# A change to a kernel

A Trainium2 kernel in raw Bass. Each change is traced through the code before it is run; then its result is given, and at the end why.

## The inputs

From the reference program:

~~~python
kernel_name = 'mk_gnn_preln_d1_gnn_r8_d8cb73'
_drawn_inputs = setup_inputs
def setup_inputs(seed: int=0):
    np.random.seed(seed)
    _w = jnp.asarray
    def _rec_inputs():
        import jax
        import jax.numpy as jnp
        _gk = jax.random.key(seed)
        x = -0.0001006 + 1 * jax.random.normal(jax.random.fold_in(_gk, 1), (12500, 48), jnp.float32)
        src = jax.random.randint(jax.random.fold_in(_gk, 2), (400000,), 0, 12500, jnp.int32)
        dst = jnp.minimum((12500 * jax.random.uniform(jax.random.fold_in(_gk, 3), (400000,)) ** 2.0).astype(jnp.int32), 99999)
        _o = jnp.argsort(dst, stable=True)
        src = src[_o]
        dst = dst[_o]
        edge_attr_32 = 0.000189758 + 1.00013 * jax.random.normal(jax.random.fold_in(_gk, 11), (400000, 32), jnp.float32)
        return (x, src, dst, edge_attr_32)
    x, src, dst, edge_attr_32 = _rec_inputs()
    def _L0_gnn_setup():
        import jax, jax.numpy as jnp
        import numpy as np
        N_NODES = 12500
        key = jax.random.key(seed)
        k1, k2, k3, k4, k5, k6 = jax.random.split(key, 6)
        node_dim, edge_dim, hidden = (48, 32, 128)
        E = 200000
        x = jax.random.normal(k1, (N_NODES, node_dim), dtype=jnp.float32)
        edge_index = jax.random.randint(k2, (2, E), 0, N_NODES, dtype=jnp.int64)
        edge_attr = jax.random.normal(k3, (E, edge_dim), dtype=jnp.float32)
        in_dim = 2 * node_dim + edge_dim
        s1 = 1.0 / np.sqrt(in_dim)
        s2 = 1.0 / np.sqrt(hidden)
        W1 = jax.random.uniform(k4, (in_dim, hidden), minval=-s1, maxval=s1, dtype=jnp.float32)
        b1 = jax.random.uniform(k5, (hidden,), minval=-s1, maxval=s1, dtype=jnp.float32)
        W2 = jax.random.uniform(k6, (hidden, node_dim), minval=-s2, maxval=s2, dtype=jnp.float32)
        b2 = jnp.zeros((node_dim,), dtype=jnp.float32)
        return {'x': x, 'edge_index': edge_index, 'edge_attr': edge_attr, 'W1': W1, 'b1': b1, 'W2': W2, 'b2': b2}
    _L0_gnn_all = _L0_gnn_setup()
    _L0_gnn_in = {k: v for k, v in _L0_gnn_all.items() if k in ('W1', 'b1', 'W2', 'b2')}
    del _L0_gnn_all
    return {'x': x, 'src': src, 'dst': dst, 'edge_attr_32': edge_attr_32, 'L0_gnn_W1': _L0_gnn_in['W1'], 'L0_gnn_b1': _L0_gnn_in['b1'], 'L0_gnn_W2': _L0_gnn_in['W2'], 'L0_gnn_b2': _L0_gnn_in['b2']}
def setup_inputs(seed=0):
    import zlib
    import numpy as np
    out = dict(_drawn_inputs(seed))
    spreads = {'L0_gnn_b2': (0.0, 0.1)}
    factors = {}
    for name, (base, spread) in spreads.items():
        noise = np.random.default_rng([zlib.crc32(name.encode()), seed]).standard_normal(out[name].shape)
        drawn = base * np.exp(spread * noise) if base else spread * noise
        out[name] = jnp.asarray(drawn.astype(out[name].dtype))
    for name, factor in factors.items():
        out[name] = (out[name] * factor).astype(out[name].dtype)
    return out
~~~

## The kernel

This version passes the check below. Parts that the changes do not touch are left out, as marked.

~~~python
from contextlib import ExitStack
import concourse.bass as bass
from concourse import mybir
F32 = mybir.dt.float32
I32 = mybir.dt.int32
F32R = mybir.dt.float32r
ALU = mybir.AluOpType
ACT = mybir.ActivationFunctionType
AX = mybir.AxisListType
ds = bass.ds
P = 128
BANK = 512
TILES = 4
SLOTS = 4
WIN = 48
EPS = 1e-5
PAD_NODE = 64
PERIOD = 8
BLOCKS = 10
PARTS = 10
RUN_COLS = 5
HT_SLOTS = 4
def gnn(nc, x_main, x_last, x_t, src_t, src_p, dst_t, dst_n, edge_t, w1, b1, w2, b2, out_t):
    feat, n_nodes = x_t.shape
# ... lines 25 to 27 left out
    e_cols = TILES * P
    groups = n_tiles // TILES
    true_tiles = n_tiles - 3
    n_edges = true_tiles * P
    cycles = (groups + 1) // (PERIOD + 1)
    items = cycles - 1
    fetched = cycles * PERIOD
    p_cols = items * e_cols // P
    span = BLOCKS * P
    split = 2 * feat
    runs = TILES * PARTS // RUN_COLS
    full = n_nodes // P
    last = n_nodes - full * P
    node_tiles = full + 1
    padded = node_tiles * P
    chunk_tiles, units = 14, 7
    chunks = node_tiles // chunk_tiles
    e_row = 64
    k_rows = e_row + edge_feat
    h_rows = 2 * feat + 1
# ... lines 48 to 53 stand in the diff
    assert chunks * chunk_tiles == node_tiles and chunk_tiles == 2 * units
# ... lines 55 to 61 stand in the diff
    key_row = nc.dram_tensor("key_row", [P, p_cols], F32).ap()
    base_row = nc.dram_tensor("base_row", [1, groups], F32).ap()
    ctx = ExitStack()
    with ctx:
        def sb(name, shape, dt=F32):
            return ctx.enter_context(nc.sbuf_tensor(name, shape, dt))
        def sem(name):
            return ctx.enter_context(nc.semaphore(name))
# ... lines 70 to 72 left out
        dst_rel = sb("dst_rel", [P, n_tiles])
        gath = sb("gath", [P, SLOTS, TILES, hidden])
        lhs = sb("lhs", [k_rows, SLOTS, e_cols])
        rhs = sb("rhs", [k_rows, SLOTS, hidden])
        onehot = sb("onehot", [P, SLOTS, TILES, WIN])
        deg = sb("deg", [WIN, SLOTS])
# ... lines 79 to 84 stand in the diff
        h_tmp = sb("h_tmp", [P, 2, chunk_tiles, feat])
        p_hot_sb = sb("p_hot", [P, 2 * BLOCKS * P], F32R)
        p_h = sb("p_h", [P, TILES, 2, feat], F32R)
        rhs_p = sb("rhs_p", [P, hidden])
        p_b2_deg = sb("p_b2_deg", [P, feat])
# ... lines 90 to 99 left out
        w2_sb = sb("w2_sb", [hidden, feat])
        b2_bc = sb("b2_bc", [P, feat])
        ident = sb("ident", [P, P])
        ones_row = sb("ones_row", [1, P])
        ones_col = sb("ones_col", [P, 1])
        iota_gen = sb("iota_gen", [P, gen_cols])
        iota_part = sb("iota_part", [P, 1])
        base_f = sb("base_f", [1, groups])
        base_i = sb("base_i", [1, groups], I32)
# ... lines 109 to 111 left out
        settled = sb("settled", [1, 1], I32)
        gen_idx = sb("gen_idx", [P, 2], I32)
        gen_dst = sb("gen_dst", [P, 2])
        gen_rel = sb("gen_rel", [P, gen_k])
        gen_off = sb("gen_off", [P, gen_k])
        gen_msg = sb("gen_msg", [P, feat])
        out_sb = nodes[0:feat, 0:n_nodes]
# ... lines 119 to 121 left out
        dst_bc = nodes[e_row:e_row + WIN, win_at:win_at + SLOTS * e_cols].rearrange("p (s c) -> p s c", s=SLOTS)
        first_node = nodes[e_row:e_row + WIN, win_at + SLOTS * e_cols:win_at + SLOTS * e_cols + groups]
        bc_at = win_at + SLOTS * e_cols + groups
        base_bc = nodes[:, bc_at:bc_at + groups]
        p_dst_bc = nodes[e_row:e_row + WIN, 0:e_cols]
        dst_nat = dst_rel[:]
        h_parts = h_tab[:]
        gen_oh = h_tab[:].rearrange("p q f -> p (q f)")[:, 0:gen_k * gen_cols].rearrange("p (k c) -> p k c", k=gen_k)
        x_sb = work[:].rearrange("p (j f) -> p j f", f=feat)
        at = 0
        def part(cols):
            nonlocal at
            at += cols
            assert at <= node_tiles * feat
            return work[:, at - cols:at]
        p_hot = p_hot_sb[:].rearrange("p (b i e) -> p b i e", b=2, i=BLOCKS)
        p_sel = part(2 * PARTS * split).rearrange("p (b j w) -> p b j w", b=2, j=PARTS)
        p_above = part((PARTS + 1) * TILES).rearrange("p (j t) -> p j t", t=TILES)
        p_mask = part(PARTS * TILES).rearrange("p (j t) -> p j t", t=TILES)
        p_key = part(e_cols)
        p_lhs = part(e_cols)
        p_r = part(e_cols).rearrange("p (t h) -> p t h", t=TILES)
        p_onehot = part(TILES * WIN).rearrange("p (t w) -> p t w", t=TILES)
# ... lines 145 to 147 left out
        gen_a = gath[:, 2, 0, :]
        gen_zt = gath[:, 3, 0, :]
        ps = ctx.enter_context(nc.psum_tensor("ps", [P, 8, BANK], F32))
        ps_ab = ps[:, 0:4, :].rearrange("p s (j w) -> p s j w", j=2)
        ps_ht = ps[0:2 * feat, 4:6, 0:2 * P]
# ... lines 153 to 158 stand in the diff
        iota_ps = ps[:, 7, 0:WIN]
        key_iota_ps = ps[:, 7, WIN:WIN + BLOCKS]
        stores = ((0, 3), (3, 7))
        store_of = [k for k, (u0, u1) in enumerate(stores) for _ in range(u0, u1)]
        x_first, x_second, x_rest = sem("x_first"), sem("x_second"), sem("x_rest")
        x_tail, xt_in, pads_zero = sem("x_tail"), sem("xt_in"), sem("pads_zero")
# ... lines 165 to 173 left out
        settled_step, settled_ready = sem("settled_step"), sem("settled_ready")
        stat_step, var_ready, std_ready, rstd_ready = sem("stat_step"), sem("var_ready"), sem("std_ready"), sem("rstd_ready")
        h_ready, h_turned, ht_ready = sem("h_ready"), sem("h_turned"), sem("ht_ready")
# ... lines 177 to 185 left out
        folded, out_added = sem("folded"), sem("out_added")
        out_stored = sem("out_stored")
# ... lines 188 to 190 left out
        key_step, key_stored = sem("key_step"), sem("key_stored")
        hi_ready, lo_ready, wide_zero, w_hi_ready, w_lo_ready = sem("hi_ready"), sem("lo_ready"), sem("wide_zero"), sem("w_hi_ready"), sem("w_lo_ready")
        p_sum_step = sem("p_sum_step")
        p_key_in, p_loaded, p_dst_in = sem("p_key_in"), sem("p_loaded"), sem("p_dst_in")
        p_hot_ready, p_run_done, p_above_ready, p_mask_ready = sem("p_hot_ready"), sem("p_run_done"), sem("p_above_ready"), sem("p_mask_ready")
        p_picked, p_h_ready, p_turned, p_lhs_ready = sem("p_picked"), sem("p_h_ready"), sem("p_turned"), sem("p_lhs_ready")
        p_dst_hot, p_dst_hot_t, p_z_ready, p_r_ready = sem("p_dst_hot"), sem("p_dst_hot_t"), sem("p_z_ready"), sem("p_r_ready")
        p_b2_ready, p_summed, p_copied = sem("p_b2_ready"), sem("p_summed"), sem("p_copied")
        p_folded, p_out_added = sem("p_folded"), sem("p_out_added")
# ... lines 200 to 203 left out
        key_flat = key_row.rearrange("p t -> (p t)").unsqueeze(0)
        def group_of(k, it):
            return k // PERIOD * (PERIOD + 1) + k % PERIOD + it * (PERIOD + 1)
        def fills(k, it):
            return k // SLOTS + 1 + PERIOD // SLOTS * it
        def p_group(c, it):
            return PERIOD + (c + it) * (PERIOD + 1)
        block = ctx.enter_context(nc.Block())
        @block.sync
        def _(sp):
# ... lines 214 to 228 left out
            for s in range(SLOTS):
                sp.dma_start(rhs[e_row:k_rows, s, :], w1[2 * feat:2 * feat + edge_feat, :]).then_inc(we_in, 16)
            sp.dma_start(rhs_p[0:feat, :], w1[feat:2 * feat, :]).then_inc(we_in, 16)
            sp.dma_start(rhs_p[feat:e_row, :], w1[2 * feat:2 * feat + edge_feat // 2, :]).then_inc(we_in, 16)
            sp.dma_start(rhs_p[e_row + WIN:P, :], w1[2 * feat + edge_feat // 2:2 * feat + edge_feat, :]).then_inc(we_in, 16)
            sp.dma_start(w2_sb[:], w2).then_inc(w2_in, 16)
            sp.dma_start(b2_bc[:], b2.partition_broadcast(P)).then_inc(w2_in, 16)
            def load_edges(k, it, first):
                s, g, u = it * PERIOD + k, group_of(k, it), k % SLOTS
                if not first:
                    sp.wait_ge(z_ready, s - SLOTS + 1)
# ... lines 240 to 245 stand in the diff
                    sp.dma_start(base_row, base_f[:]).then_inc(base_stored, 16)
                if c == 3:
                    sp.wait_ge(base_stored, 16)
                    sp.dma_start(base_bc, base_row.partition_broadcast(P)).then_inc(base_spread, 16)
                    sp.wait_ge(dst_float, 1)
# ... lines 251 to 257 left out
                                 ).then_inc(a_stored[k][c % 2], 16)
                if c == 4:
                    sp.wait_ge(key_step, PARTS)
                    sp.dma_start(key_row, key_sb[:, 2, :]).then_inc(key_stored, 16)
                    sp.wait_ge(dst_row_stored, 16)
# ... lines 263 to 277 stand in the diff
                    sp.wait_ge(p_z_ready, n)
                sp.dma_start(p_dst_bc, dst_flat[:, ds(g * e_cols, e_cols)].partition_broadcast(WIN)).then_inc(p_dst_in, 16)
                sp.dma_start(p_lhs[feat:e_row, :], edge_t[0:edge_feat // 2, ds(g * e_cols, e_cols)]).then_inc(p_loaded, 16)
                sp.dma_start(p_lhs[e_row + WIN:P, :], edge_t[edge_feat // 2:edge_feat, ds(g * e_cols, e_cols)]
                             ).then_inc(p_loaded, 16)
                base = sp.value_load(base_i[0:1, ds(g, 1)], min_val=0, max_val=n_nodes - WIN)
                sp.dma_start(rhs_p[e_row:e_row + WIN, :], a_table[ds(base, WIN), :]).then_inc(p_loaded, 16)
            def cycle(c, it, first=False, final=False, more=True):
                for j in range(PERIOD):
                    k = c * PERIOD + j
# ... lines 288 to 300 stand in the diff
            for k in range(SLOTS):
                load_a(k, 0)
            cycle(0, 0, first=True)
            cycle(1, 0)
            with sp.Fori(0, cycles - 4) as it:
# ... lines 306 to 319 stand in the diff
                sp.wait_ge(out_added, fetched)
                sp.wait_ge(p_out_added, items)
                def load_tile(t):
                    sp.dma_start(gen_idx[:, 0:1], src_t[:, ds(t, 1)], allow_slow_non_contiguous=True).then_inc(g_idx_in, 16)
                    sp.dma_start(gen_idx[:, 1:2], dst_t[:, ds(t, 1)], allow_slow_non_contiguous=True).then_inc(g_idx_in, 16)
                    sp.dma_start(lhs[e_row:k_rows, 1, 0:P], edge_t[:, ds(t * P, P)]).then_inc(g_e_in, 16)
                load_tile(0)
                with sp.Fori(1, true_tiles) as t:
                    sp.wait_ge(g_acc, t * rounds)
                    sp.sem_inc(waited)
                    load_tile(t)
                sp.wait_ge(g_acc, true_tiles * rounds)
            with sp.Else():
# ... lines 333 to 343 stand in the diff
            nc.gpsimd.memset(ident[:], 0.0).then_inc(ident_zero, 1)
            pool.wait_ge(ident_zero, 1)
            nc.gpsimd.affine_select(out=ident[:], in_=ident[:], compare_op=ALU.not_equal, fill=1.0, base=0,
                                    pattern=[[-1, P]], channel_multiplier=1).then_inc(ident_ready, 1)
            nc.gpsimd.memset(ones_row[:], 1.0).then_inc(ones_ready, 1)
            nc.gpsimd.memset(ones_col[:], 1.0).then_inc(ones_ready, 1)
            nc.gpsimd.memset(lhs[0:e_row, :, :], 0.0).then_inc(ones_ready, 1)
            nc.gpsimd.memset(rhs[0:e_row, :, :], 0.0).then_inc(ones_ready, 1)
            nc.gpsimd.iota(iota_gen[:], [[1, gen_cols]], base=0, channel_multiplier=0,
                           allow_small_or_imprecise_dtypes=True).then_inc(iota_ready, 1)
            nc.gpsimd.iota(gen_off[:], [[gen_cols, gen_k]], base=0, channel_multiplier=0,
                           allow_small_or_imprecise_dtypes=True).then_inc(iota_ready, 1)
            nc.gpsimd.iota(iota_part[:], [[0, 1]], base=0, channel_multiplier=1,
                           allow_small_or_imprecise_dtypes=True).then_inc(iota_ready, 1)
            nc.gpsimd.iota(key_iota[:], [[P, BLOCKS]], base=0, channel_multiplier=1,
                           allow_small_or_imprecise_dtypes=True).then_inc(iota_ready, 1)
            nc.gpsimd.iota(part_from[:], [[span, PARTS + 1]], base=0, channel_multiplier=0,
                           allow_small_or_imprecise_dtypes=True).then_inc(iota_ready, 1)
            for k in range(len(stores)):
                pool.wait_ge(b_stored[k][0], 16 * ((chunks + 1) // 2))
                pool.wait_ge(b_stored[k][1], 16 * (chunks // 2))
            def gather_group(k, it):
                s, u = it * PERIOD + k, k % SLOTS
                pool.wait_ge(idx_ready, s + 1)
                pool.sem_inc(waited)
                for t in range(TILES):
# ... lines 370 to 372 left out
            with pool.Fori(0, cycles) as it:
                for k in range(PERIOD):
                    gather_group(k, it)
            pool.wait_ge(flag_ready, 1)
            outside = pool.value_load(flag[0:1, 0:1], min_val=0, max_val=n_edges)
            with pool.If(outside > 0):
                pool.wait_ge(summed, fetched)
                with pool.Fori(0, true_tiles) as t:
# ... lines 381 to 389 left out
        def _(act):
# ... lines 391 to 393 left out
            def keep_hi(c):
                act.wait_ge(h_ready, c + 1)
# ... lines 396 to 414 left out
            for c in range(chunks):
                for u in range(units):
                    if u == 1 and c + 1 < chunks:
                        root(c + 1)
                    if u == 3 and c + 1 < chunks:
                        keep_hi(c + 1)
                    if c * units + u + 1 < chunks * units:
                        take_ht(c * units + u + 1)
                    take_ab(c, u)
                    if c == chunks - 1 and u == 0:
                        act.wait_ge(src_in, 32)
                        for s in range(SLOTS):
                            nc.scalar.copy(idx[:, s, :], src_sb[:, s * TILES:(s + 1) * TILES]).then_inc(idx_ready, 1)
# ... lines 428 to 430 left out
            act.wait_ge(w2_in, 32)
            for k in range(len(stores)):
                act.wait_ge(b_stored[k][0], 16 * ((chunks + 1) // 2))
                act.wait_ge(b_stored[k][1], 16 * (chunks // 2))
                act.wait_ge(a_stored[k][0], 16 * ((chunks + 1) // 2))
# ... lines 436 to 442 stand in the diff
                nc.scalar.copy(idx[:, u, :], src_sb[:, ds(g * TILES, TILES)]).then_inc(idx_ready, 1)
            def weigh_b2(k, it):
                s, u = it * PERIOD + k, k % SLOTS
                act.wait_ge(hott_ready, s + 1)
                if k >= 4:
                    act.wait_ge(folded, it * (PERIOD // 2) + k // 2 - 1)
                act.sem_inc(waited)
                r = e_row * (k % 2)
                nc.scalar.activation(b2_deg[r:r + WIN, k // 2 % 2, :], b2_bc[0:WIN, :], ACT.Copy, scale=deg[:, u:u + 1]
                                     ).then_inc(b2_ready, 1)
            def rectify(k, it):
                s, u = it * PERIOD + k, k % SLOTS
# ... lines 455 to 457 left out
            def pick(r, c, it):
# ... lines 459 to 461 left out
                if q == 0 and (t >= 2 or c):
                    act.wait_ge(p_h_ready, n * TILES + t - 1)
# ... lines 464 to 473 left out
            def rectify_p(c, it):
                n = c + it
                if c:
                    act.wait_ge(p_folded, n)
                act.sem_inc(waited)
                nc.scalar.activation(p_b2_deg[e_row:e_row + WIN, :], b2_bc[e_row:e_row + WIN, :], ACT.Copy,
                                     scale=p_deg[e_row:e_row + WIN, :]).then_inc(p_b2_ready, 1)
                act.wait_ge(p_z_ready, n + 1)
                nc.scalar.activation(p_r, ps_p.rearrange("p (t h) -> p t h", t=TILES), ACT.Relu).then_inc(p_r_ready, 1)
            def cycle(c, it, first=False, final=False):
                for j in range(PERIOD):
                    k = c * PERIOD + j
                    if k >= SLOTS:
                        take_idx(k, it)
# ... lines 488 to 493 stand in the diff
                        pick(j - 1, c, it)
                    if j == 4 and not first:
                        keep_p_h(c - 1, it)
                    if j == 6 and not first:
                        rectify_p(c - 1, it)
            cycle(0, 0, first=True)
            cycle(1, 0)
            with act.Fori(0, cycles - 3) as it:
                cycle(2, it)
            cycle(cycles - 1, 0, final=True)
            for k in range(fetched, fetched + 3):
# ... lines 505 to 507 left out
            outside = act.value_load(flag[0:1, 0:1], min_val=0, max_val=n_edges)
            with act.If(outside > 0):
                with act.Fori(0, true_tiles) as t:
# ... lines 511 to 513 left out
                    nc.scalar.copy(gen_zt, ps[:, 1, 0:P]).then_inc(g_rt, 1)
            with act.Else():
                act.nop()
        @block.vector
        def _(dve):
            def stats(c, between=None, aside=None):
                xc = x_sb[:, c * chunk_tiles:(c + 1) * chunk_tiles, :]
                nc.vector.tensor_reduce(stat[:, 0, :], xc, AX.X, ALU.add).then_inc(stat_step, 1)
                if between is not None:
                    split_lo(between)
                dve.wait_ge(stat_step, 4 * c + 1)
                nc.vector.scalar_tensor_tensor(
                    xc, stat[:, 0, :].unsqueeze(2).to_broadcast([P, chunk_tiles, feat]), -1.0 / feat, xc,
                    ALU.mult, ALU.add).then_inc(stat_step, 1)
# ... lines 528 to 530 left out
                nc.vector.tensor_reduce(stat[:, 1, :], sq_sb[:], AX.X, ALU.add).then_inc(stat_step, 1)
                dve.wait_ge(stat_step, 4 * c + 4)
                nc.vector.tensor_scalar(stat[:, 2, :], stat[:, 1, :], 1.0 / feat, EPS, ALU.mult, ALU.add
# ... lines 534 to 537 left out
                if c:
                    dve.wait_ge(h_ready, c)
                nc.vector.reciprocal(stat[:, 4, :], stat[:, 3, :]).then_inc(rstd_ready, 1)
            def write_h(c):
                dve.wait_ge(rstd_ready, c + 1)
                nc.vector.scalar_tensor_tensor(
                    h_tmp[:, c % 2, :, :], x_sb[:, c * chunk_tiles:(c + 1) * chunk_tiles, :], 0.0,
                    stat[:, 4, :].unsqueeze(2).to_broadcast([P, chunk_tiles, feat]),
                    ALU.max, ALU.mult).then_inc(h_ready, 1)
            def split_lo(c):
                part = slice(c * chunk_tiles, (c + 1) * chunk_tiles)
                dve.wait_ge(hi_ready, c + 1)
                nc.vector.tensor_tensor(h_parts[:, part, feat:2 * feat], h_tmp[:, c % 2, :, :],
                                        h_parts[:, part, 0:feat].bitcast(F32), ALU.subtract).then_inc(lo_ready, 1)
            nc.vector.memset(w_raw[:], 0.0).then_inc(pads_zero, 1)
            dve.wait_ge(ident_ready, 1)
            nc.vector.tensor_copy(ident_r[:], ident[:]).then_inc(pads_zero, 1)
# ... lines 555 to 558 left out
            nc.vector.tensor_copy(pair_ident[0:WIN, 0:WIN], ident[0:WIN, 0:WIN]).then_inc(pair_ready, 1)
            nc.vector.tensor_copy(pair_ident[e_row:e_row + WIN, WIN:2 * WIN],
                                  ident[e_row:e_row + WIN, e_row:e_row + WIN]).then_inc(pair_ready, 1)
# ... lines 562 to 572 left out
            def find_bases():
                dve.wait_ge(dst_in, 16)
                firsts = dst_sb[0:1, :].rearrange("p (g t) -> p g t", t=TILES)[:, :, 0]
                nc.vector.tensor_scalar(base_f[:], firsts, float(n_nodes - WIN), None, ALU.min).then_inc(base_ready, 1)
                nc.vector.tensor_scalar(base_i[:], firsts, float(n_nodes - WIN), None, ALU.min).then_inc(base_ready, 1)
# ... lines 578 to 580 left out
            def split_keys():
# ... lines 582 to 589 left out
                nc.vector.scalar_tensor_tensor(key_f, part_f, -float(span), src_f, ALU.mult, ALU.add).then_inc(key_step, 1)
            def find_rel():
# ... lines 592 to 596 left out
                nc.vector.tensor_tensor(
                    dst_rel[:].rearrange("p (g t) -> p g t", t=TILES), dst_sb[:].rearrange("p (g t) -> p g t", t=TILES),
                    base_bc.unsqueeze(2).to_broadcast([P, groups, TILES]), ALU.subtract).then_inc(rel_ready, 1)
# ... lines 600 to 614 left out
            nc.vector.tensor_scalar(late_min[:, 1:2], late_min[:, 0:1], float(front), None, ALU.is_ge
                                    ).then_inc(settled_step, 1)
            dve.wait_ge(cov_summed, 1)
            nc.vector.tensor_scalar(flag[:], ps_cov, -1.0, float(n_edges), ALU.mult, ALU.add
# ... lines 619 to 621 left out
            nc.vector.scalar_tensor_tensor(settled[:], flag[:], 0.0, late_min[:, 1:2], ALU.is_equal, ALU.mult
                                           ).then_inc(settled_ready, 1)
# ... lines 624 to 626 left out
            def make_hot(k, it):
                s, g, u = it * PERIOD + k, group_of(k, it), k % SLOTS
                if k >= SLOTS:
                    dve.wait_ge(summed, s - SLOTS + 1)
                nc.vector.tensor_tensor(
                    onehot[:, u, :, :], iota_ps.unsqueeze(1).to_broadcast([P, TILES, WIN]),
                    dst_rel[:, ds(g * TILES, TILES)].unsqueeze(2).to_broadcast([P, TILES, WIN]),
                    ALU.is_equal).then_inc(hot_ready, 1)
            def make_hot_t(k, it):
                s, g, u = it * PERIOD + k, group_of(k, it), k % SLOTS
# ... lines 637 to 641 left out
                nc.vector.tensor_scalar(lhs[0:WIN, u, :], dst_bc[:, u, :], first_node[:, ds(g, 1)], None,
                                        ALU.is_equal, ALU.add, accum_out=deg[:, u:u + 1]).then_inc(hott_ready, 1)
            def add_z(k, it):
                s, u = it * PERIOD + k, k % SLOTS
                dve.wait_ge(z_ready, s + 1)
                dve.wait_ge(gathered[u], 16 * TILES * fills(k, it))
                z = gath[:, u, :, :].rearrange("p t h -> p (t h)")
                nc.vector.tensor_tensor(z, ps_z[:, k % 2, :], z, ALU.add).then_inc(z_added, 1)
            def copy_sums(k, it):
# ... lines 651 to 666 stand in the diff
                    dve.wait_ge(p_key_in, 16 * (n + 1))
                if t >= 2 or c:
                    dve.wait_ge(p_run_done, n * runs + 2 * (t - 1))
                nc.vector.tensor_tensor(
                    p_hot[:, t % 2, :, :], p_key[:, t * P:(t + 1) * P].unsqueeze(1).to_broadcast([P, BLOCKS, P]),
                    key_iota_ps.unsqueeze(2).to_broadcast([P, BLOCKS, P]), ALU.is_equal).then_inc(p_hot_ready, 1)
            def part_masks(c, it):
# ... lines 674 to 676 left out
                nc.vector.tensor_tensor(
                    p_above, src_sb[:, ds(g * TILES, TILES)].unsqueeze(1).to_broadcast([P, PARTS + 1, TILES]),
                    part_from[:].unsqueeze(2).to_broadcast([P, PARTS + 1, TILES]), ALU.is_ge).then_inc(p_above_ready, 1)
# ... lines 680 to 684 left out
            def sum_picked(t, c, it):
                n = c + it
                done = 3 * (n * TILES + t)
                sel = p_sel[:, t % 2, :, :]
                dve.wait_ge(p_picked, n * runs + 2 * (t + 1))
                nc.vector.tensor_tensor(sel[:, 0:5, :], sel[:, 0:5, :], sel[:, 5:10, :], ALU.add).then_inc(p_sum_step, 1)
                dve.wait_ge(p_sum_step, done + 1)
                nc.vector.tensor_tensor(sel[:, 0:2, :], sel[:, 0:2, :], sel[:, 2:4, :], ALU.add).then_inc(p_sum_step, 1)
                dve.wait_ge(p_sum_step, done + 2)
                nc.vector.tensor_tensor(sel[:, 0, :], sel[:, 0, :], sel[:, 4, :], ALU.add).then_inc(p_sum_step, 1)
# ... lines 695 to 697 left out
                nc.vector.tensor_tensor(p_h[:, t, :, :].rearrange("p s f -> p (s f)"), sel[:, 0, :], sel[:, 1, :], ALU.add
                                        ).then_inc(p_h_ready, 1)
            def dst_hot_p(c, it):
# ... lines 701 to 703 left out
                nc.vector.tensor_tensor(
                    p_onehot, iota_ps.unsqueeze(1).to_broadcast([P, TILES, WIN]),
                    dst_rel[:, ds(g * TILES, TILES)].unsqueeze(2).to_broadcast([P, TILES, WIN]),
                    ALU.is_equal).then_inc(p_dst_hot, 1)
            def dst_hot_t_p(c, it):
# ... lines 709 to 711 left out
                if c:
                    dve.wait_ge(p_z_ready, n)
                    dve.wait_ge(p_b2_ready, n)
                nc.vector.tensor_scalar(p_lhs[e_row:e_row + WIN, :], p_dst_bc, first_node[:, ds(g, 1)], None,
                                        ALU.is_equal, ALU.add, accum_out=p_deg[e_row:e_row + WIN, :]
# ... lines 717 to 737 stand in the diff
                        sum_picked(2, c - 1, it)
                    if j == 1 and not final:
                        key_hot(1, c, it)
                    if j == 2 and not first:
                        sum_picked(3, c - 1, it)
                        dst_hot_t_p(c - 1, it)
                    if j == 3 and not final:
                        key_hot(2, c, it)
                    if j == 4 and not final:
                        sum_picked(0, c, it)
                    if j == 4 and not first:
                        dst_hot_p(c - 1, it)
                    if j == 5 and not final:
                        key_hot(3, c, it)
                    if j == 6 and not final:
# ... lines 753 to 768 stand in the diff
            cycle(0, 0, first=True)
            cycle(1, 0)
            with dve.Fori(0, cycles - 4) as it:
                cycle(2, it)
            cycle(cycles - 2, 0, more=False)
            cycle(cycles - 1, 0, final=True, more=False)
# ... lines 775 to 784 stand in the diff
                    dve.wait_ge(g_idx_in, 32 * (t + 1))
                    nc.vector.tensor_scalar(gen_dst[:, 0:1], inside[:, ds(t, 1)], -1.0, 1.0, ALU.mult, ALU.add
                                            ).then_inc(g_step, 1)
                    dve.wait_ge(g_step, 4 * t + 1)
                    nc.vector.scalar_tensor_tensor(gen_dst[:, 1:2], gen_idx[:, 1:2], 1.0, gen_dst[:, 0:1],
                                                   ALU.add, ALU.mult).then_inc(g_step, 1)
                    dve.wait_ge(g_step, 4 * t + 2)
                    nc.vector.scalar_tensor_tensor(gen_rel[:], gen_dst[:, 1:2].to_broadcast([P, gen_k]), -1.0,
                                                   gen_off[:], ALU.add, ALU.subtract)
                    dve.wait_ge(g_gathered, 32 * (t + 1))
                    dve.wait_ge(g_z, t + 1)
                    nc.vector.tensor_tensor(gen_z, ps[:, 0, 0:hidden], gen_b, ALU.add).then_inc(g_step, 1)
                    dve.wait_ge(g_step, 4 * t + 3)
                    nc.vector.tensor_tensor(gen_z, gen_z, gen_a, ALU.add).then_inc(g_step, 1)
                    dve.wait_ge(g_prod, t + 1)
                    nc.vector.tensor_tensor(gen_msg[:], ps[:, 2, 0:feat], b2_bc[:], ALU.add).then_inc(g_msg, 1)
                    dve.wait_ge(g_step, 4 * t + 4)
                    dve.sem_inc(waited)
                    with dve.Fori(0, rounds) as r:
                        k = t * rounds + r
                        nc.vector.tensor_tensor(gen_oh[:], iota_gen[:].unsqueeze(1).to_broadcast([P, gen_k, gen_cols]),
                                                gen_rel[:].unsqueeze(2).to_broadcast([P, gen_k, gen_cols]),
                                                ALU.is_equal).then_inc(g_hot, 1)
                        dve.wait_ge(g_hot, k + 1)
                        nc.vector.tensor_scalar(gen_rel[:], gen_rel[:], float(gen_k * gen_cols), None, ALU.subtract)
                        dve.wait_ge(g_sum, k + 1)
                        part = out_sb[:, ds(r * (gen_k * gen_cols), gen_k * gen_cols)].rearrange(
                            "p (k n) -> p k n", k=gen_k)
                        nc.vector.tensor_tensor(part, ps[0:feat, 3:3 + gen_k, 0:gen_cols], part, ALU.add).then_inc(g_acc, 1)
                        dve.wait_ge(g_acc, k + 1)
            with dve.Else():
                dve.nop()
        @block.tensor
        def _(pe):
            def turn_h(n):
# ... lines 820 to 823 left out
                for j in range(2):
                    mm = nc.tensor.matmul(ps_ht[:, n % 2, j * P:(j + 1) * P], h_parts[:, 2 * n + j, :], ident_r[:],
                                          start=True, stop=True)
                mm.then_inc(h_turned, 1)
            def products(n):
# ... lines 829 to 831 left out
                for j in range(2):
                    for w in range(2):
                        mm = nc.tensor.matmul(ps_ab[:, n % 4, j, :],
                                              h_t[:, n % HT_SLOTS, j * P:(j + 1) * P],
                                              w_ab[:, w, :, :].rearrange("p t h -> p (t h)"), start=(w == 0), stop=(w == 1))
                mm.then_inc(prod_ready, 1)
# ... lines 838 to 850 left out
            pe.wait_ge(ab_ready, chunks * units)
            def make_z(k, it):
                s, u = it * PERIOD + k, k % SLOTS
                pe.wait_ge(hott_ready, s + 1)
                for t in range(TILES):
                    mm = nc.tensor.matmul(ps_z[:, k % 2, t * P:(t + 1) * P], lhs[:, u, t * P:(t + 1) * P],
                                          rhs[:, u, :], start=True, stop=True)
                mm.then_inc(z_ready, 1)
            def make_sums(k, it):
                s, u = it * PERIOD + k, k % SLOTS
                pe.wait_ge(r_ready, s + 1)
                for t in range(TILES):
                    mm = nc.tensor.matmul(ps_sum[:, k % 2 * WIN:(k % 2 + 1) * WIN], gath[:, u, t, :], onehot[:, u, t, :],
                                          start=(t == 0), stop=(t == TILES - 1))
                mm.then_inc(summed, 1)
            def fold(k, it):
                pe.wait_ge(sums_copied, it * (PERIOD // 2) + k // 2 + 1)
                nc.tensor.matmul(ps_out, w2_sb[:], sums[:], start=True, stop=False)
                nc.tensor.matmul(ps_out, b2_deg[:, k // 2 % 2, :], pair_ident[:], start=False, stop=True
                                 ).then_inc(folded, 1)
            def run_p(r, c, it):
                n, t, q = c + it, r // 2, r % 2
                if r >= 2 or c:
                    pe.wait_ge(p_picked, n * runs + r - 1)
                for i in range(BLOCKS):
                    first = i + RUN_COLS * BLOCKS * q
                    mm = nc.tensor.matmul(
                        ps_run[:, r % 2, :].rearrange("p (j w) -> p j w", j=RUN_COLS), p_hot[:, t % 2, i, :],
                        h_parts[:, first:first + BLOCKS * (RUN_COLS - 1) + 1:BLOCKS, :],
                        start=(i == 0), stop=(i == BLOCKS - 1))
                mm.then_inc(p_run_done, 1)
            def turn_p(c, it):
                pe.wait_ge(p_h_ready, TILES * (c + it + 1))
                for t in range(TILES):
                    for s in range(2):
                        mm = nc.tensor.matmul(ps_p[0:feat, t * P:(t + 1) * P], p_h[:, t, s, :], ident_r[:],
                                              start=(s == 0), stop=(s == 1))
                mm.then_inc(p_turned, 1)
            def make_z_p(c, it):
                pe.wait_ge(p_lhs_ready, c + it + 1)
                for t in range(TILES):
                    mm = nc.tensor.matmul(ps_p[:, t * P:(t + 1) * P], p_lhs[:, t * P:(t + 1) * P], rhs_p[:],
                                          start=True, stop=True)
                mm.then_inc(p_z_ready, 1)
# ... lines 895 to 915 stand in the diff
                        turn_p(c - 1, it)
                    if k >= 1:
# ... lines 918 to 934 stand in the diff
                if k == fetched:
# ... lines 936 to 941 stand in the diff
                pe.wait_ge(p_out_added, items)
                with pe.Fori(0, true_tiles) as t:
                    pe.wait_ge(g_e_in, 16 * (t + 1))
                    pe.sem_inc(waited)
                    nc.tensor.matmul(ps[:, 0, 0:hidden], lhs[e_row:k_rows, 1, 0:P], rhs[e_row:k_rows, 0, :],
                                     start=True, stop=True).then_inc(g_z, 1)
                    pe.wait_ge(g_r, t + 1)
                    nc.tensor.transpose(ps[:, 1, 0:P], gen_z, ident[:]).then_inc(g_turned, 1)
                    pe.wait_ge(g_rt, t + 1)
                    nc.tensor.matmul(ps[:, 2, 0:feat], gen_zt, w2_sb[:], start=True, stop=True).then_inc(g_prod, 1)
                    pe.wait_ge(g_msg, t + 1)
                    pe.sem_inc(waited)
                    with pe.Fori(0, rounds) as r:
                        pe.wait_ge(g_hot, t * rounds + r + 1)
                        for k in range(gen_k):
                            mm = nc.tensor.matmul(ps[0:feat, 3 + k, 0:gen_cols], gen_msg[:], gen_oh[:, k, :].bitcast(F32),
                                                  start=True, stop=True)
                        mm.then_inc(g_sum, 1)
            with pe.Else():
                pe.nop()
_INS = ["x_main", "x_last", "x_t", "src_t", "src_p", "dst_t", "dst_n", "edge_t", "w1", "b1", "w2", "b2"]
def layouts(x, src, dst, edge, w1, b1, w2, b2):
# ... lines 964 to 966 left out
    short = -len(src) % (TILES * P)
# ... lines 968 to 970 left out
    own = src.reshape(-1, TILES * P)[PERIOD::PERIOD + 1]
# ... lines 972 to 985 left out
    out = nc.dram_tensor("out_t", given[2].shape, F32, kind="ExternalOutput").ap()
# ... lines 987 to 989 left out
~~~

## The check

Each version is built for the chip and then run in the instruction-level simulator with its race detector on. The run must end, and the outputs must be finite and agree with the reference within bounds. A version can fail by a data race, a semaphore race, a deadlock, NaN or inf, wrong values, a read of memory that it has not written, or a refusal by the build. The simulator fills memory that was never written with NaN and refuses most reads of bytes that still belong to an earlier tile.

## Change 1, to the kernel above

~~~diff
--- before.py
+++ after.py
@@ -48,6 +48,8 @@
     late = 16
     late_groups = late + 2
     front = n_nodes * 95 // 100
+    pieces = 5
+    piece, front_piece = n_nodes // pieces, front // pieces
     gen_cols, gen_k = 500, 5
     rounds = n_nodes // (gen_cols * gen_k)
     assert hidden == P and 0 < last < P and feat == WIN and k_rows <= P
@@ -55,7 +57,7 @@
     assert groups * e_cols == edge_cols and cycles * (PERIOD + 1) == groups + 1 and cycles > 4
     assert BLOCKS * PARTS >= node_tiles and RUN_COLS * split <= BANK and runs == PERIOD
     assert PERIOD == 2 * SLOTS
-    assert rounds * gen_cols * gen_k == n_nodes
+    assert rounds * gen_cols * gen_k == n_nodes and piece * pieces == n_nodes and front_piece * pieces == front
     a_table = nc.dram_tensor("a_table", [padded, hidden], F32).ap()
     b_table = nc.dram_tensor("b_table", [padded, hidden], F32).ap()
     dst_row = nc.dram_tensor("dst_row", [P, n_tiles], F32).ap()
@@ -79,6 +81,7 @@
         b2_deg = sb("b2_deg", [e_row + WIN, 2, feat])
         pair_ident = sb("pair_ident", [e_row + WIN, 2 * WIN])
         sums = sb("sums", [P, 2 * WIN])
+        sums_p = sb("sums_p", [P, WIN])
         idx = sb("idx", [P, SLOTS, TILES], I32)
         work = sb("work", [P, node_tiles * feat])
         h_tab = sb("h_tab", [P, BLOCKS * PARTS, 2 * feat], F32R)
@@ -153,6 +156,8 @@
         ps_z = ps[:, 0:2, :]
         ps_sum = ps[:, 2, 0:2 * WIN]
         ps_out = ps[0:feat, 3, 0:2 * WIN]
+        ps_sum_p = ps[:, 2, 2 * WIN:3 * WIN]
+        ps_out_p = ps[0:feat, 3, 2 * WIN:3 * WIN]
         ps_cov = ps[0:1, 4, 0:1]
         ps_run = ps[:, 4:6, 0:RUN_COLS * split]
         ps_p = ps[:, 6, :]
@@ -240,6 +245,11 @@
                 sp.dma_start(dst_bc[:, u, :], dst_flat[:, ds(g * e_cols, e_cols)].partition_broadcast(WIN)
                              ).then_inc(dst_loaded[u], 16)
                 sp.dma_start(lhs[e_row:k_rows, u, :], edge_t[:, ds(g * e_cols, e_cols)]).then_inc(loaded[u], 16)
+            def load_key(c, it, first=False):
+                n = c + it
+                if not first:
+                    sp.wait_ge(p_hot_ready, TILES * n)
+                sp.dma_start(p_key, key_flat[:, ds(n * e_cols, e_cols)].partition_broadcast(P)).then_inc(p_key_in, 16)
             for c in range(chunks):
                 if c == 2:
                     sp.wait_ge(base_ready, 2)
@@ -263,15 +273,25 @@
                     sp.wait_ge(ones_ready, 4)
                     for k in range(SLOTS):
                         load_edges(k, 0, True)
+                if c == 5:
+                    sp.wait_ge(key_stored, 16)
+                    sp.wait_ge(h_ready, chunks)
+                    load_key(0, 0, True)
             def load_a(k, it):
                 g, u = group_of(k, it), k % SLOTS
                 base = sp.value_load(base_i[0:1, ds(g, 1)], min_val=0, max_val=n_nodes - WIN)
                 sp.dma_start(rhs[0:WIN, u, :], a_table[ds(base, WIN), :]).then_inc(loaded[u], 16)
-            def load_key(c, it, first=False):
-                n = c + it
-                if not first:
-                    sp.wait_ge(p_hot_ready, TILES * n)
-                sp.dma_start(p_key, key_flat[:, ds(n * e_cols, e_cols)].partition_broadcast(P)).then_inc(p_key_in, 16)
+            def store_front(k):
+                part = slice(k * front_piece, (k + 1) * front_piece)
+                if k == 0:
+                    sp.wait_ge(settled_ready, 1)
+                    sp.wait_ge(out_added, fetched - late)
+                    sp.wait_ge(p_out_added, items - 1)
+                front_settled = sp.value_load(settled[0:1, 0:1], min_val=0, max_val=1)
+                with sp.If(front_settled > 0):
+                    sp.dma_start(out_t[:, part], out_sb[:, part]).then_inc(out_stored, 16)
+                with sp.Else():
+                    sp.nop()
             def load_p(c, it, first=False):
                 n, g = c + it, p_group(c, it)
                 if not first:
@@ -288,13 +308,12 @@
                     if k >= SLOTS:
                         load_edges(k, it, False)
                         load_a(k, it)
+                    if final and j >= 3:
+                        store_front(j - 3)
                     if j == 0 and not first:
                         load_p(c - 1, it, c == 1)
                     if j == PERIOD - 1 and more:
                         load_key(c + 1, it)
-            sp.wait_ge(key_stored, 16)
-            sp.wait_ge(h_ready, chunks)
-            load_key(0, 0, True)
             for k in range(len(stores)):
                 sp.wait_ge(a_stored[k][0], 16 * ((chunks + 1) // 2))
                 sp.wait_ge(a_stored[k][1], 16 * (chunks // 2))
@@ -306,14 +325,6 @@
                 cycle(2, it)
             cycle(cycles - 2, 0, more=False)
             cycle(cycles - 1, 0, final=True, more=False)
-            sp.wait_ge(settled_ready, 1)
-            front_settled = sp.value_load(settled[0:1, 0:1], min_val=0, max_val=1)
-            with sp.If(front_settled > 0):
-                sp.wait_ge(out_added, fetched - late)
-                sp.wait_ge(p_out_added, items - 1)
-                sp.dma_start(out_t[:, 0:front], out_sb[:, 0:front]).then_inc(out_stored, 16)
-            with sp.Else():
-                sp.nop()
             sp.wait_ge(flag_ready, 1)
             outside = sp.value_load(flag[0:1, 0:1], min_val=0, max_val=n_edges)
             with sp.If(outside > 0):
@@ -333,11 +344,14 @@
                 sp.wait_ge(out_added, fetched)
                 sp.wait_ge(p_out_added, items)
             sp.dma_start(out_t[:, front:n_nodes], out_sb[:, front:n_nodes]).then_inc(out_stored, 16)
+            front_settled = sp.value_load(settled[0:1, 0:1], min_val=0, max_val=1)
             with sp.If(front_settled < 1):
-                sp.dma_start(out_t[:, 0:front], out_sb[:, 0:front]).then_inc(out_stored, 16)
+                for k in range(pieces):
+                    part = slice(k * front_piece, (k + 1) * front_piece)
+                    sp.dma_start(out_t[:, part], out_sb[:, part]).then_inc(out_stored, 16)
             with sp.Else():
                 sp.nop()
-            sp.wait_ge(out_stored, 32)
+            sp.wait_ge(out_stored, 16 * (pieces + 1))
         @block.gpsimd
         def _(pool):
             nc.gpsimd.memset(x_sb[:, full, :], 0.0).then_inc(tail_zero, 1)
@@ -436,7 +450,8 @@
                 act.wait_ge(a_stored[k][1], 16 * (chunks // 2))
             act.wait_ge(rel_ready, 1)
             act.wait_ge(first_ready, 1)
-            act.dma_start(out_sb, x_t).then_inc(xt_in, 16)
+            def load_x(k):
+                act.dma_start(out_sb[:, k * piece:(k + 1) * piece], x_t[:, k * piece:(k + 1) * piece]).then_inc(xt_in, 16)
             def take_idx(k, it):
                 s, g, u = it * PERIOD + k, group_of(k, it), k % SLOTS
                 act.wait_ge(summed, s - SLOTS + 1)
@@ -488,6 +503,9 @@
                     if k >= 3:
                         weigh_b2(k - 3, it)
                         rectify(k - 3, it)
+                    if first and k == 3:
+                        for x in range(pieces):
+                            load_x(x)
                     if j == 0 and not first:
                         pick(runs - 1, c - 1, it)
                     if j > 0 and not final:
@@ -651,16 +669,16 @@
                 dve.wait_ge(summed, it * PERIOD + k + 1)
                 nc.vector.tensor_copy(sums[:], ps_sum).then_inc(sums_copied, 1)
             def add_out(k, it, after_p=None):
+                bases = [dve.value_load(base_i[0:1, ds(group_of(k - 1 + h, it), 1)], min_val=0, max_val=n_nodes - WIN)
+                         for h in range(2)]
                 dve.wait_ge(folded, it * (PERIOD // 2) + k // 2 + 1)
                 if after_p is not None:
                     dve.wait_ge(p_out_added, after_p + it + 1)
                 for h in range(2):
-                    s, g = it * PERIOD + k - 1 + h, group_of(k - 1 + h, it)
                     if k > 1 or h:
-                        dve.wait_ge(out_added, s)
-                    base = dve.value_load(base_i[0:1, ds(g, 1)], min_val=0, max_val=n_nodes - WIN)
-                    nc.vector.tensor_tensor(out_sb[:, ds(base, WIN)], ps_out[:, h * WIN:(h + 1) * WIN],
-                                            out_sb[:, ds(base, WIN)], ALU.add).then_inc(out_added, 1)
+                        dve.wait_ge(out_added, it * PERIOD + k - 1 + h)
+                    nc.vector.tensor_tensor(out_sb[:, ds(bases[h], WIN)], ps_out[:, h * WIN:(h + 1) * WIN],
+                                            out_sb[:, ds(bases[h], WIN)], ALU.add).then_inc(out_added, 1)
             def key_hot(t, c, it):
                 n = c + it
                 if t == 0:
@@ -717,21 +735,17 @@
                                         ).then_inc(p_dst_hot_t, 1)
             def copy_sums_p(c, it):
                 dve.wait_ge(p_summed, c + it + 1)
-                nc.vector.tensor_copy(sums[:, 0:WIN], ps_sum[:, 0:WIN]).then_inc(p_copied, 1)
+                nc.vector.tensor_copy(sums_p[:], ps_sum_p).then_inc(p_copied, 1)
             def add_out_p(c, it, k):
                 n, g = c + it, p_group(c, it)
+                base = dve.value_load(base_i[0:1, ds(g, 1)], min_val=0, max_val=n_nodes - WIN)
                 dve.wait_ge(p_folded, n + 1)
                 dve.wait_ge(out_added, it * PERIOD + k + 1)
-                base = dve.value_load(base_i[0:1, ds(g, 1)], min_val=0, max_val=n_nodes - WIN)
-                nc.vector.tensor_tensor(out_sb[:, ds(base, WIN)], ps_out[:, 0:WIN], out_sb[:, ds(base, WIN)], ALU.add
+                nc.vector.tensor_tensor(out_sb[:, ds(base, WIN)], ps_out_p, out_sb[:, ds(base, WIN)], ALU.add
                                         ).then_inc(p_out_added, 1)
             def cycle(c, it, first=False, final=False, more=True):
                 for j in range(PERIOD):
                     k = c * PERIOD + j
-                    early = j == 7 and not first
-                    if early:
-                        add_out(k - 4, it)
-                        copy_sums_p(c - 1, it)
                     if k >= 3:
                         add_z(k - 3, it)
                     if j == 0 and not first:
@@ -753,16 +767,18 @@
                         sum_picked(1, c, it)
                     if j == 7 and more:
                         key_hot(0, c + 1, it)
-                    if early:
-                        add_out_p(c - 1, it, k - 4)
                     make_hot(k, it)
                     make_hot_t(k, it)
-                    if j % 2 and k >= 5 and not early:
+                    if j % 2 and k >= 5:
                         if k == 5:
-                            dve.wait_ge(xt_in, 16)
-                        add_out(k - 4, it, c - 2 if j == 1 and c > 1 else None)
+                            dve.wait_ge(xt_in, 16 * pieces)
+                        add_out(k - 4, it, c - 2 if j == 3 and c > 1 else None)
+                    if j == 1 and c > 1:
+                        add_out_p(c - 2, it, k - 4)
                     if j % 2 == 0 and k >= 4:
                         copy_sums(k - 3, it)
+                    if j == 0 and c > 1:
+                        copy_sums_p(c - 2, it)
                     if j == 0 and not final:
                         part_masks(c, it)
             key_hot(0, 0, 0)
@@ -775,10 +791,13 @@
             for k in range(fetched, fetched + 3):
                 add_z(k - 3, 0)
                 if k % 2:
-                    add_out(k - 4, 0, items - 1)
+                    add_out(k - 4, 0)
+                    add_out_p(items - 1, 0, k - 4)
                 else:
                     copy_sums(k - 3, 0)
-            add_out(fetched - 1, 0)
+                if k == fetched:
+                    copy_sums_p(items - 1, 0)
+            add_out(fetched - 1, 0, items - 1)
             outside = dve.value_load(flag[0:1, 0:1], min_val=0, max_val=n_edges)
             with dve.If(outside > 0):
                 with dve.Fori(0, true_tiles) as t:
@@ -895,21 +914,16 @@
             def make_sums_p(c, it):
                 pe.wait_ge(p_r_ready, c + it + 1)
                 for t in range(TILES):
-                    mm = nc.tensor.matmul(ps_sum[:, 0:WIN], p_r[:, t, :], p_onehot[:, t, :], start=(t == 0), stop=(t == TILES - 1))
+                    mm = nc.tensor.matmul(ps_sum_p, p_r[:, t, :], p_onehot[:, t, :], start=(t == 0), stop=(t == TILES - 1))
                 mm.then_inc(p_summed, 1)
             def fold_p(c, it):
                 pe.wait_ge(p_copied, c + it + 1)
-                nc.tensor.matmul(ps_out[:, 0:WIN], w2_sb[:], sums[:, 0:WIN], start=True, stop=False)
-                nc.tensor.matmul(ps_out[:, 0:WIN], p_b2_deg[e_row:e_row + WIN, :], ident[e_row:e_row + WIN, e_row:e_row + WIN],
+                nc.tensor.matmul(ps_out_p, w2_sb[:], sums_p[:], start=True, stop=False)
+                nc.tensor.matmul(ps_out_p, p_b2_deg[e_row:e_row + WIN, :], ident[e_row:e_row + WIN, e_row:e_row + WIN],
                                  start=False, stop=True).then_inc(p_folded, 1)
             def cycle(c, it, first=False, final=False):
                 for j in range(PERIOD):
                     k = c * PERIOD + j
-                    if j == 7 and not first:
-                        make_sums_p(c - 1, it)
-                        if not final:
-                            run_p(j, c, it)
-                        fold_p(c - 1, it)
                     if k >= 3:
                         make_sums(k - 3, it)
                     if j == 3 and not first:
@@ -918,17 +932,22 @@
                         make_z(k - 1, it)
                     if j == 5 and not first:
                         make_z_p(c - 1, it)
-                    if not final and (j != 7 or first):
+                    if j == 7 and not first:
+                        make_sums_p(c - 1, it)
+                    if not final:
                         run_p(j, c, it)
                     if j % 2 == 0 and k >= 4:
                         fold(k - 3, it)
+                    if j == 0 and c > 1:
+                        fold_p(c - 2, it)
             pe.wait_ge(pair_ready, 2)
             pe.wait_ge(wide_zero, 1)
             pe.wait_ge(flag_ready, 1)
             pe.wait_ge(p_hot_ready, 1)
             cycle(0, 0, first=True)
-            with pe.Fori(0, cycles - 2) as it:
-                cycle(1, it)
+            cycle(1, 0)
+            with pe.Fori(0, cycles - 3) as it:
+                cycle(2, it)
             cycle(cycles - 1, 0, final=True)
             for k in range(fetched, fetched + 3):
                 make_sums(k - 3, 0)
@@ -936,6 +955,8 @@
                     make_z(k - 1, 0)
                 if k % 2 == 0:
                     fold(k - 3, 0)
+                if k == fetched:
+                    fold_p(items - 1, 0)
             outside = pe.value_load(flag[0:1, 0:1], min_val=0, max_val=n_edges)
             with pe.If(outside > 0):
                 pe.wait_ge(out_added, fetched)
~~~

### Trace

1. Hunks, in order.
- Constants `pieces = 5`, `piece` and `front_piece`, plus an assert.
- New SBUF `sums_p` [P, 48].
- New PSUM views `ps_sum_p` (bank 2, columns 96:144) and `ps_out_p` (bank 3, columns 96:144).
- `load_key` is defined earlier, and its first call moves to `c == 5` of the SP chunk loop.
- `store_front` runs in SP's final cycle at j 3..7, and the tail store is cut into five (`out_stored`, `settled`).
- The ACT load of `out_sb` is cut into five and moved to k == 3 (`xt_in`).
- DVE `add_out` and `add_out_p` load bases before waiting. The item's copy moves to j 0 and its addition to j 1 of cycle n+2.
- PE `make_sums_p` and `fold_p` use the new columns. `fold_p` moves to j 0 of cycle n+2, and the loops are re-peeled. The DVE and PE tails are extended.

2. Numbers. 400000 edges with 512 per group give 782 groups, so 783 / 9 = 87 cycles, items = 86, fetched = 696. n_nodes = 12500, front = 11875, front_piece = 2375, piece = 2500. Both asserts hold. node_tiles = 98 and chunks = 7. `sums_p` adds 192 bytes per partition, which is small growth.

3. First key load. Can SP block at `c == 5` on `sp.wait_ge(h_ready, chunks)`? ACT calls `keep_hi(c + 1)` at u == 3, so `keep_hi(6)` waits for h_ready 7 inside ACT's chunk 5. Chunk 5's remaining `take_ab` calls come after it. The SP store ending in `a_stored[k][c % 2]` stands before this block, so h_ready 7 does not need SP to go further. `key_stored` was issued at c == 4. `p_key` overlays `x_sb`, whose last printed reader is `write_h(6)`, and that increments h_ready to 7. `key_sb` is declared in lines left out, but `key_stored` covers its DMA read. Closed as far as printed.

4. Loading x. Five DMAs raise `xt_in` to 80, and the only changed wait is `16 * pieces` = 80, the full total. No partial count is used, as the Trainium skill's DMA page requires. ACT issues them at k = 3 and DVE first waits at k = 5. ACT at k = 3 needs `add_z(0)`, which DVE runs at its own k = 3. No cycle of waits.

5. Front stores. In SP's final cycle k = 691 at j = 3, after the loads for 691. `store_front(0)` waits out_added ≥ 680 and p_out_added ≥ 85. Count 680 comes from `add_out(679)` at DVE k = 683. Count 85 is item 84, added at cycle 86, j = 1, k = 689. Its edge loads were already issued, so there is no deadlock. What is still to be added is fetched groups 680..695, which are groups 765..781, plus item 85, which is group 773. All lie in the last 18 groups (764 on). Their lowest base is near 12500·(0.978)² ≈ 11950, above 11875, and `settled` tests that. Five pieces plus the tail give 96 on either branch, equal to `16 * (pieces + 1)`.

6. Cycle indices. PE runs 0, 1, Fori(0, 84) as cycles 2..85, then 86. `fold_p(c - 2, it)` and `copy_sums_p(c - 2, it)` handle item 0 at cycle 2 and item 84 at cycle 86. Item 85 is done at k == 696 in both tails. `add_out_p(85, 0, 693)` waits out_added ≥ 694, which is what `add_out(693)` leaves. The next `add_out` waits `items` = 86. In the loop, `after_p` is c - 2 at j == 3, after the addition at j == 1. The read-add-write chain on `out_sb` is ordered.

7. Buffers of the item path. `rectify_p` for item n runs at cycle n+1, j = 6, and waits p_folded ≥ n. `fold_p(n-1)` is at cycle n+1, j = 0, so it is satisfiable and protects `p_r` and `p_b2_deg`. `sums_p` is rewritten only after `add_out_p` waited on p_folded. `ps_out_p` is rewritten after p_copied of the next item, which follows `add_out_p` on DVE's FIFO.

8. Bank 2. PE writes `ps_sum_p` at j = 7, then `make_sums` at the next j = 0. DVE's `copy_sums` waits for that summed count, and the Trainium skill's TensorE page says matmuls complete in program order, so both writes are over. PE's next write of bank 2 comes after `fold` waited on sums_copied and `fold_p` on p_copied. Does a group's start flag harm another group? Each set of four matmuls is contiguous, so no group is open across another. Closed.

9. Bank 3. At k = 16 (c = 2, j = 0) PE issues `fold(13)`, which increments folded, and then `fold_p(0)`, which writes `ps_out_p` after p_copied. At k = 17 DVE runs `add_out(13)`:
`dve.wait_ge(folded, it * (PERIOD // 2) + k // 2 + 1)`
and reads `ps_out[:, h * WIN:(h + 1) * WIN]`. Both are bank 3, partitions 0..47. Does anything put that read after `fold_p`'s writes? On DVE `p_folded` is waited only inside `add_out_p`, which follows. `after_p` is None at j = 1. `make_hot(17)` waits summed 14, incremented before `fold`. `add_z(14)` waits z_ready 15, which is older. `key_hot(1)` waits for the previous cycle's runs. Not one of them covers `fold_p`.

10. The reverse order is also absent: `fold_p` waits only for p_copied, given before `add_out(13)`. So a PE write and a DVE read of one bank and quadrant are unordered in every cycle from 2, and again in the tail. Columns 0:96 and 96:144 are disjoint, so the two share no bytes. The Trainium skill's PSUM page says a TensorE write beside a VectorE read in one bank × quadrant collides even at disjoint columns, and that ordering must be by bank.

11. Does time separate them? After `copy_sums_p`, DVE has `part_masks`, `add_z`, `key_hot(1)`, `make_hot` and `make_hot_t` before `add_out`, some microseconds. PE has `run_p(0)`, ten matmuls of 480 columns, before `fold`. If PE is ahead, `fold_p` is finished in time. If DVE stands at `folded`, its read starts just as `fold_p` begins. In the tail only `add_z(694)` lies between. The overlap therefore depends on the schedule, while the missing edge does not. In the old text `fold_p` waited for a p_copied given after `add_out`, which kept bank 3 exclusive; that protection left with the `early` block.

12. Weighing. Counts, indices, deadlock and values close. The one open fault is bank 3: `fold_p` against `add_out` at j = 1. It would be reported as a PSUM bank conflict if the detector judges by ordering, or if the two overlap in simulated time. If only overlapping bytes matter, or DVE always arrives late, the version would pass. The forecast leans to the conflict, with real doubt.

Verdict before the run: it fails with a data race (chance of passing: 45 in 100).

### Result

The version failed with a data race.

~~~text
PsumBankConflict: PSUM bank conflict (core 0): DVE READ(ps) and the earlier PE WRITE(ps) both use PSUM bank 3, partitions 0-31, and nothing orders them: the earlier instruction is PE instruction #616 and engine DVE is only synchronized with PE instructions through #615.
Prior Instruction I-5111 :  PE Matmult wait:S[p_copied]>=R[PE_tmp_5108] out=[dt.float32@ps_set+1632:[[4096, 48], [1, 48]]] in=[dt.float32@sums_p_set:[[48, 128], [1, 48]], dt.float32@w2_sb_set:[[48, 128], [1, 48]]] start_tensor_calc=True stop_tensor_calc=False tile_size=(128, 64) tile_position=(0, 0) 
Current Instruction I-3119 : DVE TensorTensor out=[dt.float32@nodes_set:R[DVE_tmp_3122][[12544, 48], [1, 48]]] in=[dt.float32@ps_set+1536:[[4096, 48], [1, 48]], dt.float32@nodes_set:R[DVE_tmp_3122][[12544, 48], [1, 48]]] op=AluOpType.add  update:S[out_added]++1
~~~

## Trying a fix

Step 9 found it: ps+1632 is 3·512+96, `ps_out_p`, written by PE #616 in `fold_p`; ps+1536 is `ps_out`, read by `add_out`, synchronized only through #615. That read needs `p_folded` first, at j == 1 and in the tail.

~~~diff
--- before.py
+++ after.py
@@ -773,4 +773,6 @@
                         if k == 5:
                             dve.wait_ge(xt_in, 16 * pieces)
+                        if j == 1 and c > 1:
+                            dve.wait_ge(p_folded, c - 1 + it)
                         add_out(k - 4, it, c - 2 if j == 3 and c > 1 else None)
                     if j == 1 and c > 1:
@@ -792,4 +794,5 @@
                 add_z(k - 3, 0)
                 if k % 2:
+                    dve.wait_ge(p_folded, items)
                     add_out(k - 4, 0)
                     add_out_p(items - 1, 0, k - 4)
~~~

The wait puts both `fold_p` matmuls before the `ps_out` read. The next bank 3 write, two positions later, waits for `sums_copied`, given after both additions. Item c - 2 + it makes the count c - 1 + it, and `items` in the tail. No deadlock arises: `fold_p` needs only `p_copied`, given at j == 0. Bank 2 closes by the same counts. The remaining doubt is a second fault in the final stores or in left-out lines. Chance of passing: 86 in 100.

The patched version passed the check.

The run confirms that both bank 3 reads, in the loop and in the tail, are now ordered; no run tested either edit alone, and the patched version was not run on a chip. The patch cures the fault, giving up only `add_out`'s freedom to start before `fold_p` ends. Bank 2 is closed by `sums_copied` and `p_copied`, not by the new wait. Beyond `p_copied`, `fold_p` also queues behind `fold`'s `sums_copied`.

## Why change 1 failed

The rule comes from the message and from the PSUM page that step 10 names: two engines must be ordered per bank and quadrant, even on disjoint columns. Before the change, the `early` block placed the addition ahead of the copy that released `fold_p`. By that page, accesses that overlap in time on a chip make the run end with an error status, and the colliding read mostly returns wrong data. That overlap depends on timing and was not run.

The trace in hindsight. The forecast was right. Steps 9 and 10 decided it and hold. The recounts hold too: 782 groups, 87 cycles, 86 items, counts 680 and 85, and 96 for `out_stored`.

The result settles the doubt of steps 11 and 12: the checker judged by the missing synchronization, on disjoint columns. Step 11's "some microseconds" was a guess. Step 1 says that the tail store is cut into five. The store of `front:n_nodes` stays whole, and it is the fallback store of the front that is cut. Step 3 rested partly on left-out lines about `key_sb`, step 4 on the left-out waits of `rectify`, and step 5 on the left-out computation behind `settled`. The patched version's pass supports those closures in the simulator.

To carry over. When a change moves a second accumulation into spare columns of a PSUM bank and reschedules it, check every access to that bank by another engine, read or write, against the new accesses, by bank and quadrant rather than by column. Look also for order that came only from the old placement of a copy.
